# A change to a kernel

A Trainium2 kernel in raw Bass. Each change is traced through the code before it is run; then its result is given, and at the end why.

## The inputs

From the reference program:

~~~python
kernel_name = 'mk_gnn_preln_d4_gnn_r8_7a5aea'
~~~

The reference program's inputs, by name, type and shape:

~~~text
x: float32 [6250, 256]
src: int32 [100000]
dst: int32 [100000]
edge_type_16: int32 [100000]
edge_weight: float32 [100000]
edge_weight1: float32 [100000, 1]
L0_gnn_weight: float32 [256, 256]
L0_gnn_hop_logits: float32 [2]
L1_gnn_W_self: float32 [3, 256, 256]
L1_gnn_W_neigh: float32 [3, 256, 256]
L1_gnn_bias: float32 [3, 256]
L2_gnn_W: float32 [256, 256]
L2_gnn_b: float32 [256]
L3_gnn_weight: float32 [16, 256, 256]
L3_gnn_gate_weight: float32 [16, 256, 1]
~~~

## The kernel

This version passes the check below. Parts that the changes do not touch are left out, as marked.

~~~python
import concourse.bass as bass
from concourse import mybir
from contextlib import ExitStack
P = 128
N = 6250
E = 100000
D = 256
RELS = 16
TILES = -(-N // P)
NP = TILES * P
LAST_ROWS = N - (TILES - 1) * P
CHUNKS = -(-E // P)
STEP_TILES = -(-(CHUNKS + TILES) // P)
TAB = STEP_TILES * P
GROUP = 8
LAP = 4
# ... lines 17 to 20 left out
HIST_ROWS = 125
HIST_COLS = E // HIST_ROWS
NO_NODE = 1 << 20
SORT_SLOTS = 32
SORT_LAPS = HIST_COLS // SORT_SLOTS
COL_BLOCKS = -(-HIST_COLS // P)
FIELDS = 3
# ... lines 28 to 35 left out
ds = bass.ds
# ... lines 37 to 39 left out
class Steps:
    def __init__(self, sem, steps):
        self.sem, self.names, self.ahead = sem, [n for n, _ in steps], dict(steps)
    def at(self, name, t):
        return len(self.names) * (t - self.ahead[name] + LEAD) + self.names.index(name) + 1
def walk(eng, steps, do):
    def iteration(it, i, c):
        for n, name in enumerate(steps.names):
            a = steps.ahead[name]
            t = it + a
            if isinstance(t, int) and not 0 <= t < TILES:
                if steps.sem is not None:
                    before = len(steps.names) * (it + LEAD) + n
                    if before:
                        eng.wait_ge(steps.sem, before)
                    eng.sem_inc(steps.sem, 1)
            else:
                do[name](t, i + (c + a) // 2, (c + a) % 2)
    for it in range(-LEAD, 4):
        iteration(it, it // 2, it % 2)
    with eng.Fori(2, TILES // 2 - 2) as i:
        for c in range(2):
            iteration(2 * i + c, i, c)
    for it in range(TILES - 5, TILES + 2):
        iteration(it, it // 2, it % 2)
def over_tiles(eng, body):
    walk(eng, Steps(None, [("body", 0)]), dict(body=body))
def first(t):
    return isinstance(t, int) and t < 2
def gnn(nc, x, src, dst, edge_type, w0, w1, L0_w, L0_hop, L1_ws, L1_wn, L1_b, L2_w, L2_b, L3_w, L3_g, out):
    ctx = ExitStack()
    with ctx:
# ... lines 72 to 83 left out
        tables = [dram(f"table{l}", [NP, D]) for l in range(6)]
# ... lines 85 to 88 left out
        acc = sb("acc", [P, TILES, D])
        keep = sb("keep", [P, TILES, D])
# ... lines 91 to 96 left out
        S_idx = early[:, 0:TAB].bitcast(I32)
        S_key = early[:, TAB:2 * TAB]
        S_w = early[:, 2 * TAB:3 * TAB]
        tile_row = [sb("tile_row", [1, TAB], I32), early[0:1, 3 * TAB:4 * TAB].bitcast(I32)]
        onehot = sb("onehot", [P, 2 * GROUP, P])
        stage = sb("stage", [P, LAP * GROUP], I32)
# ... lines 103 to 117 left out
        nx = [sb(f"nx{b}", [P, D]) for b in range(2)]
        ny = [sb(f"ny{b}", [P, D]) for b in range(2)]
        nh = [sb(f"nh{b}", [P, D]) for b in range(2)]
# ... lines 121 to 123 left out
        nt = [sb(f"nt{b}", [P, D]) for b in range(2)]
# ... lines 125 to 127 left out
        keep_row = keep[:, :, :].rearrange("p a b -> p (a b)")
        acc_row = acc[:, :, :].rearrange("p a b -> p (a b)")
        ring_row = ring[:, :, :].rearrange("p a b -> p (a b)")
        class Room:
            def __init__(self, row):
                self.row, self.at = row, 0
            def take(self, n, dt=F32):
                a = self.row[:, self.at:self.at + n]
                self.at += n
                return a if dt == F32 else a.bitcast(dt)
        cells = STEP_TILES * P
# ... lines 139 to 146 stand in the diff
        thr, tnum = room.take(TILES - 1), room.take(TILES - 1)
        snum = room.take(STEP_TILES)
        step_tile, step_base = room.take(STEP_TILES), room.take(STEP_TILES)
        step_chunk = room.take(STEP_TILES, I32)
        cnt, first_step = room.take(TILES - 1), room.take(TILES - 1)
        cmp = room.take(STEP_TILES * (TILES - 1)).rearrange("p (i t) -> p i t", i=STEP_TILES)
        pad_i = room.take(3 * P, I32).rearrange("p (k e) -> p k e", e=P)
        pad_s = room.take(FIELDS * P).rearrange("p (e f) -> p e f", f=FIELDS)
        tile_i = room.take(P, I32)[0:STEP_TILES, :]
        columns = room.take(HIST_COLS)
        ones = room.take(P)
        before = room.take(HIST_COLS // 2, BF16)
# ... lines 159 to 161 left out
        rank_i = room.take(HIST_COLS, I32)[0:HIST_ROWS, :]
        begin = room.take(TILES + 1)[0:HIST_ROWS, :]
        in_block = room.take(8, BF16)
        hist_src = room.take(HIST_COLS, I32)[0:HIST_ROWS, :]
        hist_w = room.take(HIST_COLS)[0:HIST_ROWS, :]
        hist_lo, hist_hi = (room.take(HIST_COLS)[0:HIST_ROWS, :] for _ in range(2))
        hist_dst = room.take(HIST_COLS, I32)[0:HIST_ROWS, :]
        room = Room(ring_row)
        record = room.take(FIELDS * HIST_COLS)[0:HIST_ROWS, :].rearrange("p (c f) -> p c f", f=FIELDS)
        rec_stage = room.take(FIELDS * SORT_SLOTS)[0:HIST_ROWS, :].rearrange("p (c f) -> p c f", f=FIELDS)
        lo_hot = room.take(GROUP * P, BF16)[0:HIST_ROWS, :].rearrange("p (j e) -> p j e", e=P)
        hi_hot = room.take(GROUP * TILES, BF16)[0:HIST_ROWS, :].rearrange("p (j e) -> p j e", e=TILES)
# ... lines 174 to 179 stand in the diff
        msg = onehot[:, :, :].rearrange("p a b -> p (a b)").rearrange("p (u r d) -> p u r d", u=4, r=2)
        ps_sum = pb("ps_sum", [P, GROUP, D])
        ps_T = pb("ps_T", [P, 2 * D])
        ps_M = pb("ps_M", [P, 2, 2 * D])
# ... lines 184 to 186 left out
        def psem(name):
            if name not in prep:
                prep[name] = sem("p_" + name)
            return prep[name]
# ... lines 191 to 193 left out
        gath = sem("step_rows_gathered")
        weights_in = [sem(f"weights_in{n}") for n in range(5)]
        consts = sem("consts_ready")
        prep_dve = sem("prep_vector")
        prep_pe = sem("prep_tensor")
        tile_out = sem("tile_row_out")
        tile_in = sem("tile_row_in")
# ... lines 201 to 207 left out
        sort_staged = sem("sort_slots_staged")
        sorted_out = [sem(f"sorted_rows_out{h}") for h in range(2)]
# ... lines 210 to 220 left out
        acc_ready = sem("acc_ready")
# ... lines 222 to 228 left out
        class NodeStage:
            def __init__(self, name, kind, vector, scalar, tensor, pool):
                self.name, self.kind = name, kind
                self.v = Steps(sem(name + "_vector"), vector) if vector else None
                self.s = Steps(sem(name + "_scalar"), scalar) if scalar else None
                self.t = Steps(sem(name + "_tensor"), tensor) if tensor else None
                self.p = Steps(sem(name + "_pool"), pool) if pool else None
                self.load = [sem(f"{name}_loaded{b}") for b in range(2)]
                self.store = [sem(f"{name}_stored{b}") for b in range(2)]
# ... lines 238 to 244 stand in the diff
        D_V, D_S = [("sum", 2), ("rest", 1), ("low", 1), ("self", -1)], [("hT", 1), ("relu", 2), ("mid", 1), ("table", -1)]
        D1 = NodeStage("sage1", "D", D_V, D_S, [("prod", 0), ("hT", 2)], [("clear", 2)])
        D2 = NodeStage("sage2", "D", D_V, D_S, [("prod", 0), ("hT", 2)], [("clear", 2)])
        Es = NodeStage("sage3", "E", ln()[0] + ln("sum", "resid")[1], [("scaled", 2), ("std", 3)], None, [("clear", 3)])
        Fs = NodeStage("conv", "F",
                       [("arest", 1), ("alow", 1), ("m0", 0), ("biased", 1), ("leaky", 1), ("resid", 1), ("stats", 1),
                        ("moments", 1), ("m2", 0), ("rstd", 1), ("norm", 1), ("m4", 0), ("rest", 1), ("low", 1),
                        ("m6", 0)],
                       [("aT", 1), ("amid", 1), ("m1", 0), ("std", 1), ("relu", 1), ("m3", 0), ("hT", 1), ("mid", 1),
# ... lines 254 to 257 left out
        def wide(a):
            return a[:, :].rearrange("p (o d) -> p o d", o=1)
        def rows_of(t):
            return LAST_ROWS if isinstance(t, int) and t == TILES - 1 else P
        def node_rows(a, t, n=P):
            return a[ds(t * P, n), :] if not isinstance(t, int) else a[t * P:t * P + n, :]
        TABLE_TILES = [(TILES + 1) // 2, TILES // 2]
        @block.sync
        def _(sp):
# ... lines 267 to 285 left out
            def mat_store(m):
                sp.wait_ge(mat_steps, 4 * m + 4)
                sp.dma_start((splitD[m:m + 1] if isinstance(m, int) else splitD[ds(m, 1)]).rearrange(
                    "o p s c -> (o p) s c"), mat3).then_inc(mat_out, 16)
            def split_weights():
                mat_load(0, 0, 0)
                mat_load(1, 1, 0)
                with sp.Fori(1, MATS // 2) as i:
                    for b in range(2):
                        mat_store(2 * i + b - 2)
# ... lines 296 to 301 stand in the diff
                                 allow_slow_non_contiguous=True).then_inc(loaded, 16)
                else:
                    for h in range(2):
                        sp.wait_ge(sorted_out[h], 16 * (SORT_SLOTS // 2) * SORT_LAPS)
                    sp.wait_ge(psem("step_chunk"), 1)
                    sp.dma_start(last_f, by_srcD.rearrange("(i p e) f -> p i (e f)", p=P, e=P)[:, :, FIELDS * P - 2],
                                 allow_slow_non_contiguous=True).then_inc(loaded, 16)
                sp.wait_ge(psem("tile_i"), k + 1)
                sp.dma_start(tileD[k], tile_i).then_inc(tile_out, 16)
                sp.wait_ge(tile_out, 16 * (k + 1))
# ... lines 312 to 329 stand in the diff
            def load_x(t, i, b):
                n = rows_of(t)
                if not first(t):
                    sp.wait_ge(C.v.sem, C.v.at("resid", t - 2))
                sp.dma_start(nx[b][0:n, :], node_rows(x, t, n)).then_inc(C.load[b], 16)
            def put_x(t, i, b):
                sp.wait_ge(C.v.sem, C.v.at("resid", t))
                sp.dma_start(node_rows(x1D, t), ny[b][:, :]).then_inc(x1_out[b], 16)
            def put_table(t, i, b):
                sp.wait_ge(C.s.sem, C.s.at("table", t))
                sp.dma_start(node_rows(tables[2], t), nt[b][:, :]).then_inc(C.store[b], 16)
            walk_sp([("load", 3), ("x", 2), ("store", -1)], dict(load=load_x, x=put_x, store=put_table))
            for S, tab in ((D1, tables[3]), (D2, tables[4])):
                def body(t, i, b):
                    sp.wait_ge(S.s.sem, S.s.at("table", t))
                    sp.dma_start(node_rows(tab, t), nt[b][:, :]).then_inc(S.store[b], 16)
# ... lines 346 to 349 left out
            def load_x(t, i, b):
                if not first(t):
                    sp.wait_ge(Es.v.sem, Es.v.at("resid", t - 2))
                sp.dma_start(nx[b][:, :], node_rows(x1D, t)).then_inc(Es.load[b], 16)
            def put_table(t, i, b):
                sp.wait_ge(Es.s.sem, Es.s.at("scaled", t))
                sp.dma_start(node_rows(tables[5], t), nt[b][:, :]).then_inc(Es.store[b], 16)
            walk_sp([("load", 3), ("store", 1)], dict(load=load_x, store=put_table))
            dest = rel_table.rearrange("(r n) d -> n r d", r=RELS)
            def body(t, i, b):
                for u in range(RELS // 2):
                    out_by = Fs.s if u % 2 else Fs.v
                    sp.wait_ge(out_by.sem, out_by.at(f"m{u}", t))
                    to = dest[t * P:(t + 1) * P] if isinstance(t, int) else dest[ds(t * P, P)]
                    sp.dma_start(to[:, 2 * u:2 * u + 2, :], msg[:, u % 4]).then_inc(msgs_out[u % 4], 16)
            over_tiles(sp, body)
            def body(t, i, b):
                n = rows_of(t)
                sp.wait_ge(Gs.v.sem, Gs.v.at("sum", t))
                sp.dma_start(node_rows(out, t, n), nt[b][0:n, :]).then_inc(Gs.store[b], 16)
            over_tiles(sp, body)
            for b in range(2):
                sp.wait_ge(Gs.store[b], 16 * TABLE_TILES[b])
        @block.scalar
        def _(act):
# ... lines 375 to 382 left out
            act.dma_start(hist_src, src.rearrange("(p c) -> p c", p=HIST_ROWS)).then_inc(hist_in, 16)
            act.dma_start(hist_dst, dst.rearrange("(p c) -> p c", p=HIST_ROWS)).then_inc(hist_in, 16)
            act.dma_start(hist_w, w0.rearrange("(p c) -> p c", p=HIST_ROWS)).then_inc(hist_in, 16)
# ... lines 386 to 394 left out
            def body(k):
                act.wait_ge(sort_counts, k + 1)
                if not isinstance(k, int):
                    act.wait_ge(sort_ranks, k)
                nc.scalar.copy(in_block[:, 0:COL_BLOCKS], ps_h[:, 0:COL_BLOCKS]).then_inc(sort_blocks, 1)
                act.wait_ge(sort_totals, k + 1)
                if not isinstance(k, int):
                    act.wait_ge(sort_begins, k)
                nc.scalar.activation(begin[:, ds(k + 1, 1)], ps_T[0:HIST_ROWS, 0:1], ACT.Identity,
                                     bias=begin[:, ds(k, 1)]).then_inc(sort_begins, 1)
# ... lines 405 to 421 stand in the diff
            nc.scalar.activation(hop[:, 3:5], hop[:, 3:5], ACT.Exp).then_inc(misc_act, 1)
            def std(S):
                def do(t, i, b):
                    act.wait_ge(S.v.sem, S.v.at("moments", t))
                    nc.scalar.activation(mv[:, b, 2:3], mv[:, b, 1:2], ACT.Sqrt, bias=eps[:, :]).then_inc(S.s.sem, 1)
                return do
            def high(S):
                def do(t, i, b):
                    act.wait_ge(S.t.sem, S.t.at("hT", t))
                    if not first(t):
                        act.wait_ge(S.t.sem, S.t.at("prod", t - 2))
                    nc.scalar.copy(nhT[b][:, 0], TT[b]).then_inc(S.s.sem, 1)
                return do
            def mid(S):
                def do(t, i, b):
                    act.wait_ge(S.v.sem, S.v.at("rest", t))
                    nc.scalar.copy(nhT[b][:, 1], nr[b][:, :, :]).then_inc(S.s.sem, 1)
                return do
            def relu(S, after, source):
                def do(t, i, b):
# ... lines 442 to 449 stand in the diff
                def do(t, i, b):
                    act.wait_ge(S.t.sem, S.t.at("prod", t))
                    if not first(t):
                        act.wait_ge(S.store[b], 16 * i)
                    nc.scalar.copy(nt[b][:, :], ps_sum[:, 2 * b, :]).then_inc(S.s.sem, 1)
                return do
            def stage_indices(table, l):
                with act.Fori(0, LAPS) as i:
                    for k in range(LAP):
                        act.wait_ge(half_sums, 2 * (l * GROUPS + LAP * i + k + 1))
                        nc.scalar.copy(stage[:, GROUP * k:GROUP * (k + 1)],
                                       table[:, ds(GROUP * LAP * i + GROUP * k, GROUP)]).then_inc(staged, 1)
            act.wait_ge(consts, 1)
# ... lines 463 to 469 stand in the diff
            load_weights(2, 3, 4)
            stage_indices(D_idx, 2)
            for l, S in ((3, D1), (4, D2)):
                if l == 3:
                    act.wait_ge(C.t.sem, C.t.at("prod", TILES - 1))
                    load_weights(3, 5, 6)
                else:
                    act.wait_ge(D1.t.sem, D1.t.at("prod", TILES - 1))
                    load_weights(4, 7)
                walk(act, S.s, dict(hT=high(S), relu=relu(S, "sum", ny), mid=mid(S), table=table(S)))
                stage_indices(D_idx, l)
            def scaled(t, i, b):
                act.wait_ge(Es.v.sem, Es.v.at("norm", t))
                if not first(t):
                    act.wait_ge(Es.store[b], 16 * i)
                nc.scalar.activation(nt[b][:, :], nh[b][:, :], ACT.Relu, scale=dinv[:, ds(t, 1)]).then_inc(Es.s.sem, 1)
# ... lines 486 to 492 left out
            def agg(t, i, b):
                if not first(t):
                    act.wait_ge(Fs.t.sem, Fs.t.at("hT", t - 2))
                nc.scalar.activation(wide(nh[b]), acc[:, ds(t, 1), :], ACT.Copy, scale=dinv[:, ds(t, 1)]
                                     ).then_inc(Fs.s.sem, 1)
            def agg_high(t, i, b):
                act.wait_ge(Fs.t.sem, Fs.t.at("aT", t))
                nc.scalar.copy(naT[:, 0], TT[0]).then_inc(Fs.s.sem, 1)
            def agg_mid(t, i, b):
                act.wait_ge(Fs.v.sem, Fs.v.at("arest", t))
                nc.scalar.copy(naT[:, 1], nr[0][:, :, :]).then_inc(Fs.s.sem, 1)
            def relu_h(t, i, b):
                act.wait_ge(Fs.v.sem, Fs.v.at("norm", t))
                nc.scalar.activation(nh[b][:, :], nh[b][:, :], ACT.Relu).then_inc(Fs.s.sem, 1)
            def h_high(t, i, b):
                act.wait_ge(Fs.t.sem, Fs.t.at("hT", t))
                nc.scalar.copy(nhT[b][:, 0], TT[1]).then_inc(Fs.s.sem, 1)
            def h_mid(t, i, b):
                act.wait_ge(Fs.v.sem, Fs.v.at("rest", t))
                nc.scalar.copy(nhT[b][:, 1], nr[1][:, :, :]).then_inc(Fs.s.sem, 1)
# ... lines 513 to 515 left out
            def messages(u):
                def do(t, i, b):
# ... lines 518 to 530 left out
        def _(pool):
# ... lines 532 to 548 left out
            pool.wait_ge(copied, 16 * 14)
            pool.wait_ge(psem("step_chunk"), 1)
            for i in range(STEP_TILES):
                for to, table in ((raw_i[:, 0, i, :], srcD), (raw_i[:, 1, i, :], dstD), (raw_i[:, 2, i, :], typD),
                                  (raw_f[:, 3, i, :], w1D)):
# ... lines 554 to 567 stand in the diff
            for i in range(STEP_TILES):
                nc.gpsimd.indirect_dma_start(
# ... lines 570 to 580 stand in the diff
                with pool.Fori(0, LAPS) as i:
                    for k in range(LAP):
                        pool.wait_ge(staged, l * GROUPS + LAP * i + k + 1)
                        pool.sem_inc(passed, 1)
                        for j in range(GROUP):
                            slot = GROUP * k + j
                            nc.gpsimd.indirect_dma_start(
                                out=ring[:, slot, :], out_offset=None, in_=table,
                                in_offset=bass.IndirectOffsetOnAxis(ap=stage[:, slot:slot + 1], axis=0)
# ... lines 590 to 592 left out
            def clear(S, by, step):
                def do(t, i, b):
                    pool.wait_ge(by.sem, by.at(step, t))
                    nc.gpsimd.tensor_copy(acc[:, ds(t, 1), :], wide(zeros)).then_inc(S.p.sem, 1)
# ... lines 597 to 610 left out
        def _(dve):
            n = [0]
            def step(ins):
                n[0] += 1
                ins.then_inc(prep_dve, 1)
                dve.wait_ge(prep_dve, n[0])
# ... lines 617 to 622 left out
            dve.sem_inc(padded, 1)
# ... lines 624 to 643 left out
            def find_steps(k):
                dve.wait_ge(loaded, 16 * (k + 1))
                if k == 0:
                    step(nc.vector.tensor_copy(last_f, last_i))
                step(nc.vector.memset(cnt, 0.0))
                for i in range(STEP_TILES):
                    step(nc.vector.scalar_tensor_tensor(cnt, thr, last_f[:, i:i + 1], cnt, ALU.is_gt, ALU.add))
                dve.sem_inc(psem("cnt"), 1)
                dve.wait_ge(prep_pe, (STEP_TILES + 2) * k + 1)
                step(nc.vector.tensor_tensor(first_step, ps_h[:, 0:TILES - 1], tnum, ALU.add))
                for i in range(STEP_TILES):
                    step(nc.vector.tensor_scalar(cmp[:, i, :], first_step, snum[:, i:i + 1], None, ALU.is_le))
                step(nc.vector.tensor_reduce(step_tile, cmp, AX.X, ALU.add))
                step(nc.vector.tensor_tensor(step_chunk, snum, step_tile, ALU.subtract))
                step(nc.vector.tensor_scalar(step_base, step_tile, float(P), None, ALU.mult))
                dve.sem_inc(psem("step_chunk"), 1)
                dve.wait_ge(prep_pe, (STEP_TILES + 2) * k + 2)
                if k:
                    dve.wait_ge(tile_out, 16)
                nc.vector.tensor_copy(tile_i, ps_h[0:STEP_TILES, 128:128 + P]).then_inc(psem("tile_i"), 1)
            def turned(k, tables):
                for i in range(STEP_TILES):
                    dve.wait_ge(prep_pe, (STEP_TILES + 2) * k + 3 + i)
                    for q, table in enumerate(tables):
                        ins = nc.vector.tensor_copy(table[:, i * P:(i + 1) * P], ps_M[:, i % 2, q * P:(q + 1) * P])
                    ins.then_inc(psem("turned"), 1)
            find_steps(0)
            dve.sem_inc(psem("sort_start"), 1)
# ... lines 672 to 687 left out
            def body(k, b):
                pick(k, b)
                dve.wait_ge(sort_picks, 2 * k + 2)
                mask(k + 2, b)
# ... lines 692 to 702 left out
            dve.sem_inc(psem("records"), 1)
            def hots_of_columns(v):
                def body(i):
                    if not isinstance(i, int):
                        dve.wait_ge(hist_used, v * (HIST_COLS // GROUP) + i)
                    for j in range(GROUP):
                        c = GROUP * i + j
                        nc.vector.tensor_scalar(lo_hot[:, j, :], iota[0:HIST_ROWS, :], hist_lo[:, ds(c, 1)], None,
                                                ALU.is_equal).then_inc(hist_hots, 1)
                        nc.vector.tensor_scalar(hi_hot[:, j, :], iota[0:HIST_ROWS, 0:TILES], hist_hi[:, ds(c, 1)],
                                                None, ALU.is_equal).then_inc(hist_hots, 1)
# ... lines 714 to 720 left out
            dve.sem_inc(psem("hist_second"), 1)
# ... lines 722 to 727 left out
            dve.sem_inc(psem("deg"), 1)
# ... lines 729 to 744 left out
            with dve.Fori(1, MATS // 2) as i:
# ... lines 746 to 748 left out
            dve.wait_ge(gath, 16 * 4 * STEP_TILES)
            for i in range(STEP_TILES):
                step(nc.vector.tensor_copy(raw_f[:, 0, i, :], raw_i[:, 0, i, :]))
                step(nc.vector.tensor_scalar(raw_f[:, 1, i, :], raw_i[:, 1, i, :], step_base[:, i:i + 1], None,
                                             ALU.subtract))
                step(nc.vector.scalar_tensor_tensor(raw_f[:, 2, i, :], raw_i[:, 2, i, :], float(NP),
# ... lines 755 to 768 stand in the diff
            dve.wait_ge(misc_act, 2)
            small(nc.vector.reciprocal(dinv[:, :], dinv[:, :]))
            small(nc.vector.scalar_tensor_tensor(dinv[:, :], deg_src[:, :], 0.5, dinv[:, :], ALU.is_gt, ALU.mult))
# ... lines 772 to 778 stand in the diff
            def stats(S, source):
                def do(t, i, b):
                    if not first(t):
                        dve.wait_ge(S.v.sem, S.v.at("norm", t - 2))
                    if "resid" in S.v.names:
                        dve.wait_ge(S.v.sem, S.v.at("resid", t))
                    else:
                        dve.wait_ge(S.load[b], 16 * i + 16)
                    dve.sem_inc(passed, 1)
                    nc.vector.bn_stats(st6[:, b, :], source(t, b)).then_inc(S.v.sem, 1)
                return do
            def moments(S):
                def do(t, i, b):
                    dve.wait_ge(S.v.sem, S.v.at("stats", t))
                    dve.sem_inc(passed, 1)
                    nc.vector.bn_aggr(mv[:, b, 0:2], st6[:, b, :]).then_inc(S.v.sem, 1)
                return do
            def rstd(S):
                def do(t, i, b):
                    dve.wait_ge(S.s.sem, S.s.at("std", t))
                    nc.vector.reciprocal(mv[:, b, 3:4], mv[:, b, 2:3]).then_inc(S.v.sem, 1)
                return do
            def norm(S, source, to, free):
                def do(t, i, b):
                    dve.wait_ge(S.v.sem, S.v.at("rstd", t))
                    if not first(t):
                        dve.wait_ge(free[0].sem, free[0].at(free[1], t - 2))
                    nc.vector.tensor_scalar(to(b), source(t, b), mv[:, b, 0:1], mv[:, b, 3:4], ALU.subtract,
                                            ALU.mult).then_inc(S.v.sem, 1)
                return do
            def rest(S):
                def do(t, i, b):
                    dve.wait_ge(S.s.sem, S.s.at("hT", t))
                    nc.vector.tensor_tensor(nr[b][:, :, :], TT[b], nhT[b][:, 0], ALU.subtract).then_inc(S.v.sem, 1)
                return do
            def low(S):
                def do(t, i, b):
                    dve.wait_ge(S.s.sem, S.s.at("mid", t))
                    nc.vector.tensor_tensor(nhT[b][:, 2], nr[b][:, :, :], nhT[b][:, 1], ALU.subtract
                                            ).then_inc(S.v.sem, 1)
                return do
            def own(S, l):
                def do(t, i, b):
                    dve.wait_ge(S.t.sem, S.t.at("prod", t))
                    nc.vector.tensor_tensor(tile(keep, t), ps_M[:, b:b + 1, 0:D], bias[:, l:l + 1, :], ALU.add
                                            ).then_inc(S.v.sem, 1)
                return do
            def table(t, i, b):
                dve.wait_ge(A.t.sem, A.t.at("prod", t))
                if not first(t):
# ... lines 829 to 837 stand in the diff
            def sums(l, key, weight):
                row = tile_row[1 if key is S_key else 0]
                def hot(g, k, used):
                    dve.wait_ge(half_sums, 2 * used)
                    for j in range(GROUP):
                        o, s = onehot[:, GROUP * k + j, :], GROUP * g + j
                        if weight is None:
                            ins = nc.vector.tensor_scalar(o, iota[:, :], key[:, ds(s, 1)], None, ALU.is_equal)
                        else:
                            ins = nc.vector.tensor_scalar(o, iota[:, :], key[:, ds(s, 1)], weight[:, ds(s, 1)],
                                                          ALU.is_equal, ALU.mult)
                        ins.then_inc(hots, 1)
                def group(g, k, last):
# ... lines 851 to 853 left out
                    for h in range(2):
                        dve.wait_ge(half_sums, 2 * (LAP + l * GROUPS + g) + h + 1)
                        for j in range(h * HALF, (h + 1) * HALF):
                            t = dve.snap(tiles_r[j], min_val=0, max_val=TILES - 1)
                            dve.wait_ge(added, GROUP + l * STEPS + GROUP * g + j)
                            a = tile(acc, t)
                            nc.vector.tensor_tensor(a, a, ps_sum[:, j:j + 1, :], ALU.add).then_inc(added, 1)
                hot(0, 0, LAP + l * GROUPS)
                with dve.Fori(0, GROUPS // 2 - 1) as i:
                    group(2 * i, 0, False)
# ... lines 864 to 873 stand in the diff
            nc.vector.memset(acc_row, 0.0).then_inc(acc_ready, 1)
            dve.wait_ge(acc_ready, 2)
            sums(1, S_key, S_w)
            dve.wait_ge(added, GROUP + 2 * STEPS)
            def total(t, i, b):
                if not first(t):
                    dve.wait_ge(x1_out[b], 16 * i)
                    dve.wait_ge(C.v.sem, C.v.at("norm", t - 2))
                nc.vector.tensor_tensor(wide(ny[b]), tile(acc, t), tile(keep, t), ALU.add).then_inc(C.v.sem, 1)
            def resid(t, i, b):
                dve.wait_ge(C.v.sem, C.v.at("sum", t))
                dve.wait_ge(C.load[b], 16 * i + 16)
# ... lines 886 to 892 left out
            for l, S in ((3, D1), (4, D2)):
                dve.wait_ge(added, GROUP + l * STEPS)
                def total(t, i, b):
                    if not first(t):
                        dve.wait_ge(S.s.sem, S.s.at("relu", t - 2))
# ... lines 898 to 908 left out
            def resid(t, i, b):
                dve.wait_ge(Es.v.sem, Es.v.at("sum", t))
                dve.wait_ge(Es.load[b], 16 * i + 16)
                nc.vector.tensor_tensor(tile(keep, t), wide(ny[b]), wide(nx[b]), ALU.add).then_inc(Es.v.sem, 1)
            def kept(t, b):
                return keep[:, ds(t, 1), :].rearrange("p o d -> p (o d)")
            walk(dve, Es.v, dict(sum=total, resid=resid, stats=stats(Es, kept), moments=moments(Es), rstd=rstd(Es),
                                 norm=norm(Es, kept, lambda b: nh[b][:, :], (Es.s, "scaled"))))
            dve.wait_ge(Es.p.sem, Es.p.at("clear", TILES - 1))
            sums(5, S_key, None)
            def agg_rest(t, i, b):
                dve.wait_ge(Fs.s.sem, Fs.s.at("aT", t))
                nc.vector.tensor_tensor(nr[0][:, :, :], TT[0], naT[:, 0], ALU.subtract).then_inc(Fs.v.sem, 1)
            def agg_low(t, i, b):
                dve.wait_ge(Fs.s.sem, Fs.s.at("amid", t))
                nc.vector.tensor_tensor(naT[:, 2], nr[0][:, :, :], naT[:, 1], ALU.subtract).then_inc(Fs.v.sem, 1)
            def biased(t, i, b):
                dve.wait_ge(Fs.t.sem, Fs.t.at("prod", t))
                nc.vector.tensor_tensor(nx[b][:, :], ps_M[:, 0, 0:D], bias[:, 3, :], ALU.add).then_inc(Fs.v.sem, 1)
# ... lines 928 to 931 left out
            def resid(t, i, b):
                dve.wait_ge(Fs.v.sem, Fs.v.at("leaky", t))
                nc.vector.tensor_tensor(tile(keep, t), wide(nx[b]), tile(keep, t), ALU.add).then_inc(Fs.v.sem, 1)
            def h_rest(t, i, b):
                dve.wait_ge(Fs.s.sem, Fs.s.at("hT", t))
                nc.vector.tensor_tensor(nr[1][:, :, :], TT[1], nhT[b][:, 0], ALU.subtract).then_inc(Fs.v.sem, 1)
            def h_low(t, i, b):
                dve.wait_ge(Fs.s.sem, Fs.s.at("mid", t))
                nc.vector.tensor_tensor(nhT[b][:, 2], nr[1][:, :, :], nhT[b][:, 1], ALU.subtract
                                        ).then_inc(Fs.v.sem, 1)
            def messages(u):
                def do(t, i, b):
# ... lines 944 to 952 left out
            walk(dve, Fs.v, dict(arest=agg_rest, alow=agg_low, biased=biased, leaky=leaky, resid=resid,
                                 stats=stats(Fs, kept), moments=moments(Fs), rstd=rstd(Fs),
                                 norm=norm(Fs, kept, lambda b: nh[b][:, :], (Fs.t, "hT")), rest=h_rest, low=h_low,
# ... lines 956 to 961 left out
            def body(t, i, b):
                if not (isinstance(t, int) and t < 2):
                    dve.wait_ge(Gs.store[b], 16 * i)
                nc.vector.scalar_tensor_tensor(wide(nt[b]), tile(acc, t), 0.0, tile(keep, t), ALU.max, ALU.add
                                               ).then_inc(Gs.v.sem, 1)
            walk(dve, Gs.v, dict(sum=body))
        @block.tensor
        def _(pe):
            def find_steps(k):
                pe.wait_ge(psem("cnt"), k + 1)
                nc.tensor.matmul(ps_h[:, 0:TILES - 1], ones[:, :], cnt, start=True, stop=True).then_inc(prep_pe, 1)
                pe.wait_ge(psem("step_chunk"), k + 1)
                nc.tensor.transpose(ps_h[0:STEP_TILES, P:2 * P], step_tile, ident[:, :]).then_inc(prep_pe, 1)
            def turn_rows(k, fields):
                pe.wait_ge(psem("step_rows"), k + 1)
                for i in range(STEP_TILES):
                    if i + k >= 2:
                        pe.wait_ge(psem("turned"), STEP_TILES * k + i - 1)
                    for q, field in enumerate(fields):
                        ins = nc.tensor.transpose(ps_M[:, i % 2, q * P:(q + 1) * P], field(i), ident[:, :])
                    ins.then_inc(prep_pe, 1)
            pe.wait_ge(psem("iota"), 7)
            find_steps(0)
            def body(k, b, first):
                pe.wait_ge(sort_masks, k + 1)
                if not first:
                    pe.wait_ge(sort_blocks, k)
                for i in range(COL_BLOCKS):
                    ins = nc.tensor.matmul(ps_h[:, i:i + 1], masks[b][:, i * P:(i + 1) * P], ones_b[0:HIST_ROWS, :],
                                           start=True, stop=True)
                ins.then_inc(sort_counts, 1)
                if not (isinstance(k, int) and k < 2):
                    pe.wait_ge(sort_picks, 2 * (k - 1))
                to = ps_sum[0:HIST_ROWS, 4 * b:4 * b + 4, :].rearrange("p a b -> p (a b)")
                parts = [(0, 512), (512, HIST_COLS)]
                for lo, hi in parts:
                    nc.tensor.matmul(to[:, lo:hi], before[0:HIST_ROWS, 0:HIST_ROWS], masks[b][:, lo:hi], start=True,
                                     stop=False)
                pe.wait_ge(sort_blocks, k + 1)
                for i in reversed(range(COL_BLOCKS)):
                    block_counts = in_block[:, i:i + 1].to_broadcast([P, HIST_ROWS])
                    for lo, hi in parts:
                        a = max(lo, i * P)
                        if a < hi:
                            ins = nc.tensor.matmul(to[:, a:hi], block_counts, before[:, a - i * P:hi - i * P],
                                                   start=False, stop=(i == 0))
                ins.then_inc(sort_ranks, 1)
                if not first:
                    pe.wait_ge(sort_begins, k)
                for i in range(COL_BLOCKS):
                    ins = nc.tensor.matmul(ps_T[0:HIST_ROWS, 0:1], in_block[:, i:i + 1].to_broadcast([P, HIST_ROWS]),
                                           ones_b[:, :], start=(i == 0), stop=(i == COL_BLOCKS - 1))
                ins.then_inc(sort_totals, 1)
# ... lines 1015 to 1021 left out
            def turn(S):
                def do(t, i, b):
                    pe.wait_ge(S.s.sem, S.s.at("relu", t))
# ... lines 1025 to 1037 left out
            for v in range(2):
# ... lines 1039 to 1042 left out
                pe.wait_ge(psem("hist_clear"), v + 1)
                with pe.Fori(0, HIST_COLS // GROUP) as i:
                    pe.wait_ge(hist_hots, 2 * GROUP * (v * (HIST_COLS // GROUP) + i + 1))
                    for j in range(GROUP):
                        ins = nc.tensor.matmul(ps_T[:, 0:TILES], lo_hot[:, j, :], hi_hot[:, j, :], start=False,
# ... lines 1048 to 1055 stand in the diff
                    pe.wait_ge(A.v.sem, A.v.at("table", t - 2))
                product(ps_M[:, b, 0:D], nhT[b], lambda q, k: W[0][:, q, 0, k, :]).then_inc(A.t.sem, 1)
# ... lines 1058 to 1063 stand in the diff
                    for k in range(LAP):
                        g = LAP * i + k
                        pe.wait_ge(gathered[k], 16 * GROUP * (l * LAPS + i + 1))
                        for h in range(2):
                            pe.wait_ge(hots, l * STEPS + GROUP * g + HALF * (h + 1))
# ... lines 1069 to 1075 left out
            for l, (S, n) in enumerate(((C, 1), (D1, 2), (D2, 3))):
                def prod(t, i, b):
                    pe.wait_ge(S.v.sem, S.v.at("low", t))
                    if not first(t):
                        pe.wait_ge(S.v.sem, S.v.at("self", t - 2))
                        pe.wait_ge(S.s.sem, S.s.at("table", t - 2))
# ... lines 1082 to 1096 left out
            def h_turn(t, i, b):
                pe.wait_ge(Fs.s.sem, Fs.s.at("relu", t))
# ... lines 1099 to 1104 left out
            def messages(u):
                def do(t, i, b):
# ... lines 1107 to 1139 left out
~~~

## The check

Each version is built for the chip and then run in the instruction-level simulator with its race detector on. The run must end, and the outputs must be finite and agree with the reference within bounds. A version can fail by a data race, a semaphore race, a deadlock, NaN or inf, wrong values, a read of memory that it has not written, or a refusal by the build. The simulator fills memory that was never written with NaN and refuses most reads of bytes that still belong to an earlier tile.

## Change 1, to the kernel above

~~~diff
--- before.py
+++ after.py
@@ -139,8 +139,6 @@
         room = Room(keep_row)
         raw_i = room.take(3 * cells, I32).rearrange("p (k i e) -> p k i e", k=3, e=P)
         raw_f = room.take(4 * cells).rearrange("p (k i e) -> p k i e", k=4, e=P)
-        raw_s = room.take(FIELDS * cells).rearrange("p (i e f) -> p i e f", f=FIELDS, e=P)
-        raw_k = room.take(cells).rearrange("p (i e) -> p i e", e=P)
         gate_rest = room.take(2 * RELS).rearrange("p (k r) -> p k r", k=2)
         room = Room(acc_row)
         last_i, last_f = room.take(STEP_TILES, I32), room.take(STEP_TILES)
@@ -174,6 +172,9 @@
         mat = [room.take(2 * D) for b in range(2)]
         mat_rest = room.take(2 * D)
         mat3 = room.take(3 * D, BF16).rearrange("p (s c) -> p s c", s=3)
+        room = Room(ring_row)
+        raw_s = room.take(FIELDS * cells).rearrange("p (i e f) -> p i e f", f=FIELDS, e=P)
+        raw_k = room.take(cells).rearrange("p (i e) -> p i e", e=P)
         ring_b = ring_row.bitcast(BF16).rearrange("p (s r k d) -> p s r k d", s=2, r=RELS, k=2)
         W3 = [ring_b[:, 0], ring_b[:, 1],
               early[:, :].bitcast(BF16).rearrange("p (r k d) -> p r k d", r=RELS, k=2)]
@@ -238,7 +239,7 @@
         def ln(*more):
             return ([("rstd", 2), ("norm", 2)], [(n, 3) for n in more] + [("stats", 3), ("moments", 3)])
         A = NodeStage("in", "A", ln()[0] + [("rest", 1)] + ln()[1] + [("low", 1), ("table", -1)],
-                      [("hT", 1), ("relu", 2), ("mid", 1), ("std", 3)], [("prod", 0), ("hT", 2)], [("keep", 2)])
+                      [("hT", 1), ("relu", 2), ("keep", 2), ("mid", 1), ("std", 3)], [("prod", 0), ("hT", 2)], None)
         C = NodeStage("hop", "C", ln()[0] + [("rest", 1)] + ln("sum", "resid")[1] + [("low", 1), ("self", -1)],
                       [("hT", 1), ("relu", 2), ("mid", 1), ("table", -1), ("std", 3)], [("prod", 0), ("hT", 2)],
                       [("clear", 3)])
@@ -296,6 +297,19 @@
                         mat_load(2 * i + b, b, i)
                 mat_store(MATS - 2)
                 mat_store(MATS - 1)
+            def walk_sp(order, do):
+                walk(sp, Steps(None, order), do)
+            def stage_in():
+                def load_x(t, i, b):
+                    n = rows_of(t)
+                    if not first(t):
+                        sp.wait_ge(A.v.sem, A.v.at("norm", t - 2))
+                    sp.dma_start(nx[b][0:n, :], node_rows(x, t, n)).then_inc(A.load[b], 16)
+                def put_table(t, i, b):
+                    sp.wait_ge(A.v.sem, A.v.at("table", t))
+                    sp.dma_start(node_rows(tables[0], t), nt[b][:, :]).then_inc(A.store[b], 16)
+                sp.wait_ge(consts, 1)
+                walk_sp([("load", 3), ("store", -1)], dict(load=load_x, store=put_table))
             for k in range(2):
                 if k == 0:
                     sp.dma_start(last_i, dstD.rearrange("(i p) e -> p i e", p=P)[:, :, P - 1],
@@ -312,18 +326,7 @@
                 sp.dma_start(tile_row[k][0:1, :], tileD[k].rearrange("(o a) b -> o (a b)", o=1)).then_inc(tile_in, 16)
                 if k == 0:
                     split_weights()
-            def walk_sp(order, do):
-                walk(sp, Steps(None, order), do)
-            def load_x(t, i, b):
-                n = rows_of(t)
-                if not first(t):
-                    sp.wait_ge(A.v.sem, A.v.at("norm", t - 2))
-                sp.dma_start(nx[b][0:n, :], node_rows(x, t, n)).then_inc(A.load[b], 16)
-            def put_table(t, i, b):
-                sp.wait_ge(A.v.sem, A.v.at("table", t))
-                sp.dma_start(node_rows(tables[0], t), nt[b][:, :]).then_inc(A.store[b], 16)
-            sp.wait_ge(consts, 1)
-            walk_sp([("load", 3), ("store", -1)], dict(load=load_x, store=put_table))
+                    stage_in()
             sp.wait_ge(added, GROUP + STEPS)
             sp.dma_start(tables[1].rearrange("(t p) d -> p t d", p=P), acc[:, :, :]).then_inc(table_out[0], 16)
             sp.wait_ge(added, GROUP + 2 * STEPS)
@@ -405,17 +408,6 @@
             body(0)
             with act.Fori(1, TILES) as k:
                 body(k)
-            def body(i):
-                for h in range(2):
-                    if not isinstance(i, int):
-                        act.wait_ge(sorted_out[h], 16 * (SORT_SLOTS // 2) * i)
-                    n, at = SORT_SLOTS // 2, SORT_SLOTS * i + SORT_SLOTS // 2 * h
-                    nc.scalar.copy(stage[0:HIST_ROWS, n * h:n * (h + 1)], rank_i[:, ds(at, n)]).then_inc(sort_staged, 1)
-                    nc.scalar.copy(rec_stage[:, n * h:n * (h + 1), :], record[:, ds(at, n), :]).then_inc(sort_staged, 1)
-            act.wait_ge(psem("records"), 1)
-            body(0)
-            with act.Fori(1, SORT_LAPS) as i:
-                body(i)
             act.wait_ge(psem("deg"), 1)
             nc.scalar.activation(dinv[:, :], dinv[:, :], ACT.Sqrt).then_inc(misc_act, 1)
             act.wait_ge(psem("hop_logits"), 1)
@@ -442,8 +434,6 @@
                     act.wait_ge(S.v.sem, S.v.at(after, t))
                     if not first(t):
                         act.wait_ge(S.t.sem, S.t.at("hT", t - 2))
-                        if S is A:
-                            act.wait_ge(A.p.sem, A.p.at("keep", t - 2))
                     nc.scalar.activation(nh[b][:, :], source[b][:, :], ACT.Relu).then_inc(S.s.sem, 1)
                 return do
             def table(S):
@@ -463,7 +453,11 @@
             act.wait_ge(mat_out, 16 * MATS)
             load_weights(0, 0)
             load_weights(1, 1, 2)
-            walk(act, A.s, dict(hT=high(A), relu=relu(A, "norm", ny), mid=mid(A), std=std(A)))
+            def keep_h(t, i, b):
+                act.wait_ge(A.v.sem, A.v.at("norm", t))
+                nc.scalar.activation(keep[:, ds(t, 1), :], wide(ny[b]), ACT.Relu).then_inc(A.s.sem, 1)
+            walk(act, A.s, dict(hT=high(A), relu=relu(A, "norm", ny), keep=keep_h, mid=mid(A), std=std(A)))
+            act.wait_ge(psem("tables"), 1)
             stage_indices(S_idx, 0)
             stage_indices(S_idx, 1)
             walk(act, C.s, dict(hT=high(C), relu=relu(C, "norm", nh), mid=mid(C), table=table(C), std=std(C)))
@@ -554,14 +548,25 @@
                     nc.gpsimd.indirect_dma_start(
                         out=to, out_offset=None, in_=table,
                         in_offset=bass.IndirectOffsetOnAxis(ap=step_chunk[:, i:i + 1], axis=0)).then_inc(gath, 16)
-            with pool.Fori(0, SORT_LAPS) as i:
+            def body(i):
                 for h in range(2):
+                    if not isinstance(i, int):
+                        pool.wait_ge(sorted_out[h], 16 * (SORT_SLOTS // 2) * i)
+                    n, at = SORT_SLOTS // 2, SORT_SLOTS * i + SORT_SLOTS // 2 * h
+                    nc.gpsimd.tensor_copy(stage[0:HIST_ROWS, n * h:n * (h + 1)], rank_i[:, ds(at, n)]
+                                          ).then_inc(sort_staged, 1)
+                    nc.gpsimd.tensor_copy(rec_stage[:, n * h:n * (h + 1), :], record[:, ds(at, n), :]
+                                          ).then_inc(sort_staged, 1)
                     pool.wait_ge(sort_staged, 4 * i + 2 * h + 2)
                     pool.sem_inc(passed, 1)
                     for j in range(h * SORT_SLOTS // 2, (h + 1) * SORT_SLOTS // 2):
                         nc.gpsimd.indirect_dma_start(
                             out=by_srcD, out_offset=bass.IndirectOffsetOnAxis(ap=stage[0:HIST_ROWS, j:j + 1], axis=0),
                             in_=rec_stage[:, j, :], in_offset=None).then_inc(sorted_out[h], 16)
+            pool.wait_ge(psem("records"), 1)
+            body(0)
+            with pool.Fori(1, SORT_LAPS) as i:
+                body(i)
             for h in range(2):
                 pool.wait_ge(sorted_out[h], 16 * (SORT_SLOTS // 2) * SORT_LAPS)
             pool.wait_ge(psem("step_chunk"), 2)
@@ -570,11 +575,6 @@
                     out=raw_s[:, i, :, :].rearrange("p e f -> p (e f)"), out_offset=None,
                     in_=by_srcD.rearrange("(a b) f -> a (b f)", b=P),
                     in_offset=bass.IndirectOffsetOnAxis(ap=step_chunk[:, i:i + 1], axis=0)).then_inc(gath, 16)
-            def keep_h(t, i, b):
-                pool.wait_ge(A.s.sem, A.s.at("relu", t))
-                nc.gpsimd.tensor_copy(keep[:, ds(t, 1), :], wide(nh[b])).then_inc(A.p.sem, 1)
-            pool.wait_ge(psem("tables"), 1)
-            walk(pool, A.p, dict(keep=keep_h))
             def gathers(table, l, ready):
                 for s, v in ready:
                     pool.wait_ge(s, v)
@@ -755,14 +755,6 @@
                                                     raw_f[:, 0, i, :], ALU.mult, ALU.add))
             dve.sem_inc(psem("step_rows"), 1)
             turned(0, (D_idx, D_key, D_rel, D_w))
-            find_steps(1)
-            dve.wait_ge(gath, 16 * 5 * STEP_TILES)
-            for i in range(STEP_TILES):
-                step(nc.vector.tensor_scalar(raw_k[:, i, :], raw_s[:, i, :, 1], step_base[:, i:i + 1], None,
-                                             ALU.subtract))
-            dve.sem_inc(psem("step_rows"), 1)
-            turned(1, (S_idx, S_key, S_w))
-            dve.wait_ge(psem("turned"), 2 * STEP_TILES)
             small(nc.vector.tensor_tensor(hop[:, 2:3], hop[:, 0:1], hop[:, 1:2], ALU.max))
             small(nc.vector.tensor_scalar(hop[:, 3:5], hop[:, 0:2], hop[:, 2:3], None, ALU.subtract))
             dve.sem_inc(psem("hop_logits"), 1)
@@ -772,7 +764,6 @@
             small(nc.vector.tensor_tensor(hop[:, 5:6], hop[:, 3:4], hop[:, 4:5], ALU.add))
             small(nc.vector.reciprocal(hop[:, 5:6], hop[:, 5:6]))
             small(nc.vector.tensor_scalar(hop[:, 3:5], hop[:, 3:5], hop[:, 5:6], None, ALU.mult))
-            dve.sem_inc(psem("tables"), 1)
             dve.sem_inc(consts, 1)
             def tile(a, t):
                 return a[:, ds(t, 1), :]
@@ -829,9 +820,19 @@
                     dve.wait_ge(A.store[b], 16 * i)
                 nc.vector.tensor_copy(nt[b][:, :], ps_M[:, b, 0:D]).then_inc(A.v.sem, 1)
             walk(dve, A.v, dict(stats=stats(A, lambda t, b: nx[b][:, :]), moments=moments(A), rstd=rstd(A),
-                                norm=norm(A, lambda t, b: nx[b][:, :], lambda b: ny[b][:, :], (A.s, "relu")),
+                                norm=norm(A, lambda t, b: nx[b][:, :], lambda b: ny[b][:, :], (A.s, "keep")),
                                 rest=rest(A), low=low(A), table=table))
-            nc.vector.memset(acc[:, :, :].rearrange("p a b -> p (a b)"), 0.0).then_inc(acc_ready, 1)
+            find_steps(1)
+            dve.wait_ge(gath, 16 * 5 * STEP_TILES)
+            for i in range(STEP_TILES):
+                step(nc.vector.tensor_scalar(raw_k[:, i, :], raw_s[:, i, :, 1], step_base[:, i:i + 1], None,
+                                             ALU.subtract))
+            dve.sem_inc(psem("step_rows"), 1)
+            turned(1, (S_idx, S_key, S_w))
+            dve.wait_ge(psem("turned"), 2 * STEP_TILES)
+            dve.sem_inc(psem("tables"), 1)
+            dve.wait_ge(tile_in, 32)
+            nc.vector.memset(acc_row, 0.0).then_inc(acc_ready, 1)
             dve.sem_inc(added, GROUP)
             dve.wait_ge(acc_ready, 1)
             tiles_r = [dve.alloc_register(f"step_tile{j}") for j in range(GROUP)]
@@ -864,10 +865,9 @@
                     group(2 * i + 1, 1, False)
                 group(GROUPS - 2, 0, False)
                 group(GROUPS - 1, 1, True)
-            dve.wait_ge(tile_in, 32)
             sums(0, S_key, S_w)
             dve.wait_ge(added, GROUP + STEPS)
-            dve.wait_ge(A.p.sem, A.p.at("keep", TILES - 1))
+            dve.wait_ge(A.s.sem, A.s.at("keep", TILES - 1))
             small(nc.vector.scalar_tensor_tensor(keep_row, acc_row, hop[:, 3:4], keep_row, ALU.mult, ALU.add))
             small(nc.vector.tensor_scalar(S_w, S_w, hop[:, 4:5], None, ALU.mult))
             dve.wait_ge(table_out[0], 16)
@@ -1048,8 +1048,6 @@
                                                stop=False, skip_group_check=True)
                     ins.then_inc(hist_used, 1)
             turn_rows(0, [lambda i, q=q: raw_f[:, q, i, :] for q in range(4)])
-            find_steps(1)
-            turn_rows(1, [lambda i: raw_s[:, i, :, 0], lambda i: raw_k[:, i, :], lambda i: raw_s[:, i, :, 2]])
             def prod(t, i, b):
                 pe.wait_ge(A.v.sem, A.v.at("low", t))
                 if not first(t):
@@ -1058,6 +1056,8 @@
             pe.wait_ge(consts, 1)
             pe.wait_ge(weights_in[0], 16)
             walk(pe, A.t, dict(prod=prod, hT=turn(A)))
+            find_steps(1)
+            turn_rows(1, [lambda i: raw_s[:, i, :, 0], lambda i: raw_k[:, i, :], lambda i: raw_s[:, i, :, 2]])
             pe.sem_inc(half_sums, 2 * LAP)
             def sums(l):
                 with pe.Fori(0, LAPS) as i:
~~~

### Trace

1. The diff, in order.
- `raw_s`, `raw_k` leave the `keep_row` room; `gate_rest` slides down.
- `raw_s`, `raw_k` are laid at the start of `ring_row`.
- Stage `A`: the scalar list gains `keep`; the pool list becomes `None`.
- SP: the A-stage loads and stores become `stage_in()`, run in k = 0 after `split_weights()`.
- ACT: the sort staging copies leave, `relu` drops its `A.p` wait, `keep_h` arrives, and a wait on `tables` precedes `stage_indices`.
- Pool: takes the staging copies and loses its `keep` walk and `tables` wait.
- DVE: `find_steps(1)`, `raw_k`, `turned(1)` and `tables` move behind the A walk; `norm` waits on `keep`; `tile_in` 32 now precedes the `acc` memset.
- PE: `find_steps(1)` and `turn_rows(1)` move behind the A walk.

2. Space. CHUNKS = 782, TILES = 49, so STEP_TILES = 7 and `cells` = 896. `raw_s` takes words 0..2687 of the ring and `raw_k` takes 2688..3583. The ring holds 32 × 256 = 8192 words. Older tenants are `record` 0..2399, `rec_stage` 2400..2495, `lo_hot` 2496..3519 and `hi_hot` 3520..3911. The takes behind them begin no lower than 3912 if they share that room. `gate_rest` moves from word 9856 to 6272 of 12544, behind `raw_f`, so it fits.

3. Can the `raw_s` gathers overwrite live ring data? Pool waits for both `sorted_out[h]` at 16 × 16 × 25 = 6400, so all scatters have read `rec_stage`, and every copy out of `record` precedes them. Pool then waits `step_chunk` 2, which DVE raises only in `find_steps(1)`. That needs `prep_pe` ≥ 9 + 1 = 10, which PE reaches after the histogram loop and the A walk. The reads of `lo_hot` and `hi_hot` have therefore ended, for the `raw_k` write too. For the `mat` buffers, ACT waits `mat_out` before loading weights, PE waits `weights_in[0]`, and DVE finishes the A walk only after PE. Nothing remains live there.

4. Can the ring gathers of layer 0 overwrite `raw_s` or `raw_k` too early? Pool no longer waits `tables`. Each ring gather waits `staged` ≥ 1, and ACT does `act.wait_ge(psem("tables"), 1)` before `stage_indices`. DVE raises `tables` after `turned` = 14, which follows all PE transposes. The same chain keeps ACT's writes to `stage` behind the scatters that read it, because DVE had waited `gath` at 16 × 35.

5. Pool staging. For i = 0 there is no wait; h = 0 makes `sort_staged` 2 and waits 2, and h = 1 makes it 4 and waits 4. For i = 12, h = 0 first waits `sorted_out[0]` at 16 × 16 × 12 = 3072, exactly all earlier scatters of that half; the last staged wait is 4 × 24 + 4 = 100. Operands are SBUF on both sides, which GpSimd may touch. Indices near 100000 stay exact even through fp32. Could Q7 cores be out of step? Each copy keeps its partitions, and the scatter follows the full completion count. `pool.wait_ge(psem("records"), 1)` keeps the producer edge that ACT had.

6. `keep` on ACT. Is `raw_f` still live in `keep`? DVE's `turned(0)` waits for `prep_pe` 3 to 9, so PE has read all seven tile sets. The `small` operations and `consts` come later, and ACT waits `consts` before the A walk. `raw_s` and `raw_k` are no longer there. `gate_rest` has hidden users; its old place would also have been overwritten by a keep tile, while the new place is tile 24. The printed lines show no user after `consts`, though Pool's old wait was on `tables`. That leaves a small uncertainty.

7. The `ny` reuse. At tile 2, DVE's `norm` waits `A.s.at("keep", 0)`. In the list `keep` follows `relu`, so this count covers both readers of `ny[0]`. `keep_h` waits only for `norm` of the same tile. `relu` at tile 2 waits for `hT` at tile 0, which PE produces at its iteration −2 after `relu` 0, so no circle forms. `relu` no longer waits for Pool because nothing on Pool reads `nh` now. `Steps.at` derives counts from the list length, five now, and the walk uses the same list. At the end, `A.s.at("keep", 48)` guards the in-place `keep_row` operation, and the result is the same relu value.

8. Could the new order hang? SP runs k = 0, split, then `stage_in` waits `consts`. DVE reaches `consts` with `gath` 448, the splits and `misc_act` 2. ACT reaches its activations without the sort's staging copies, and Pool issues the 28 gathers before waiting `records`. `stage_in` ends with DVE's table 48; SP then loads `last_f`, giving `loaded` 32. DVE waits for that only after its A walk. PE reaches `cnt` 2 after its own A walk. Pool's `step_chunk` 2 then arrives, followed by `gath` 560. Every engine places the A walk before the second table build, so no cycle exists.

9. `ps_M`. `turn_rows(1)` for i = 0 has no `turned` wait, since i + k = 1. Its bank was last read by `table(48)`. For i = 1 the wait is 7, already met, and that bank was last read by `table(47)`. Is either open? PE first waits `step_rows` 2. DVE raises it after many waited `step` instructions behind those reads; the Trainium skill says VectorE's queue is strict FIFO. A completed later step covers the earlier reads. The first `prod` writes `ps_M` after `consts`, which follows waited `small` operations behind `turned(0)`.

10. `acc` lifetime. The tables `thr`, `snum`, `step_chunk`, `rank_i` and `ones` now live through the A walk, but no A step touches `acc`. Who still reads them at the memset? PE has passed `prep_pe` for all its reads, the Pool gathers are covered by `gath` 560, and the `tile_i` store is covered by `tile_in` 32. Moving that wait before the memset suits this use.

11. `tile_row[1]` and the S tables in `early` are written later than before. Their users `sums(0)` and `stage_indices` follow `tile_in` 32 and `tables`. Layer 0 also needs `half_sums`, which PE raises after `turn_rows(1)`. The `onehot` and `ps_sum` uses keep their order.

12. Weighing. No printed step opens a race, a cycle or an unwritten read. The riskiest new access is the raw-row gather into the ring over `record` and `lo_hot`; `pool.wait_ge(psem("step_chunk"), 2)` behind both `sorted_out` waits closes it. The remaining doubt lies in `gate_rest` and in unprinted waits. The forecast is a pass.

Verdict before the run: it passes the check (chance of passing: 84 in 100).

### Result

The version passed the check.

## Why change 1 passed

A near version failed with a data race:

~~~text
RaceCondition: Single-core race (core 0)
WRITE(acc) without proper synchronization with prior op READ(acc) that updates tile_row_out to 32, but this WRITE only waited on tile_row_out >= 16. The prior op is SDMA packets on HWDGE queue of SP (qSPDynamicHW) engines 0,1,2,3,4,5,6 (#164 on engine 0).
Prior Instruction I-238 :  SP DMACopy wait:S[p_tile_i]>=2 out=[dt.int32@tileD1_set:[[128, 7], [1, 128]]] in=[dt.int32@acc_set+1338:[[12544, 7], [1, 128]]] queue=qSPDynamicHW mode=Copy oob_is_err=True cce_op=AluOpType.bypass single_packet=False ant_dge_precooked=True  update:S[tile_row_out]+=16
[cut]
~~~

From that version to this one:

~~~diff
--- before.py
+++ after.py
@@ -832,4 +832,5 @@
             dve.wait_ge(psem("turned"), 2 * STEP_TILES)
             dve.sem_inc(psem("tables"), 1)
+            dve.wait_ge(tile_in, 32)
             nc.vector.memset(acc_row, 0.0).then_inc(acc_ready, 1)
             dve.sem_inc(added, GROUP)
@@ -865,5 +866,4 @@
                 group(GROUPS - 2, 0, False)
                 group(GROUPS - 1, 1, True)
-            dve.wait_ge(tile_in, 32)
             sums(0, S_key, S_w)
             dve.wait_ge(added, GROUP + STEPS)
~~~

The weak place is `tile_i`, which lies in the `acc` room at word 1338: 234 words up to `first_step`, then 336 + 384 + 384. SP reads it with `sp.dma_start(tileD[k], tile_i)`. DVE later clears all of `acc` with `nc.vector.memset(acc_row, 0.0)`.

In the old kernel SP finished both passes of the k loop, including `sp.wait_ge(tile_out, 16 * (k + 1))` up to 32, before it issued any A-stage load. DVE's A walk waits `A.load`, so the memset behind it inherited that order. The change puts `stage_in()` in pass 0 and `find_steps(1)` behind the walk, and that edge is gone.

`dve.wait_ge(tile_in, 32)` before the memset replaces it. SP issues the second `tile_row` load only after `tile_out` reaches 32, so `tile_in` at 32 implies that the store has read `tile_i`.

The near version has this wait only before `sums(0, S_key, S_w)`, behind the memset. Its message names I-238 reading `acc_set+1338`, and a WRITE(acc) that had waited only for `tile_row_out >= 16`, the wait in `find_steps(1)`. The message does not print the writer's id; it is likely the memset. The deciding rule comes from the message and the DMA skill page: only the full completion count shows that a DMA has finished with its bytes.

The trace in hindsight. The forecast was right. Step 10 decided it: it asks who still reads the `acc` tables at the memset and closes the store with "covered by `tile_in` 32". It does not say which old edge was lost, namely SP's wait for `tile_out` 32 ahead of the A loads. Step 12 ranks the ring gather as the riskiest access, while the near run failed at `tile_i`.

Recounted and correct: 896 cells, ring word 3583, 6400, 3072, 100, `prep_pe` 10, `gath` 448 and 560. Step 6 left `gate_rest` to unprinted users, and step 8 took the weight splits from partly left-out lines. The pass settles both doubts for the simulator; a chip was not run.

To carry over. When a DMA's source shares a buffer with a later clear, and the producing step moves past a stage whose load waits used to order the two, check that the clearing engine waits for a count that implies that DMA's full completion before the clear, not merely before the next use.
